# A change to a kernel

A Trainium2 kernel in raw Bass. Each change is traced through the code before it is run; then its result is given, and at the end why.

## The reference

~~~python
import numpy as np
import jax
import jax.numpy as jnp
def _softmax(x, axis=-1):
    return jax.nn.softmax(x, axis=axis)
def _gelu(x):
    return jax.nn.gelu(x, approximate=True)
def _silu(x):
    return jax.nn.silu(x)
def _sigmoid(x):
    return jax.nn.sigmoid(x)
def _layernorm(x, axis=-1, eps=1e-5):
    m = jnp.mean(x, axis=axis, keepdims=True)
    v = jnp.var(x, axis=axis, keepdims=True)
    return (x - m) / jnp.sqrt(v + eps)
def _scatter_add(tgt, idx, src, axis=0):
    return tgt.at[idx].add(src)
def _segment_sum(src, seg, n):
    return jax.ops.segment_sum(src, seg, n)
kernel_name = 'mk_adj_resnorm_d1_adj_256_312fcc'
def setup_inputs(seed: int = 0):
    np.random.seed(seed)
    _w = jnp.asarray
    def _rec_inputs():
        import jax
        import jax.numpy as jnp
        _gk = jax.random.key(seed)
        x = -0.0005207 + 1.001 * jax.random.normal(jax.random.fold_in(_gk, 1), (8192, 256), jnp.float32)
        _w = (1.0 + jnp.arange(8192, dtype=jnp.float32)) ** -0.5
        _w = _w / _w.mean()
        _pij = jnp.clip(0.00390625 * _w[:, None] * _w[None, :], 0.0, 1.0)
        _a = jax.random.uniform(jax.random.fold_in(_gk, 2), (8192, 8192)) < _pij
        adj = _a.astype(jnp.int32)
        return x, adj
    x, adj = _rec_inputs()
    def _L0_gnn_setup():
        import jax, jax.numpy as jnp
        import numpy as np
        N_NODES = 8192
        IN_F = 256
        OUT_F = 256
        ALPHA = 0.2
        key = jax.random.key(seed)
        k1, k2, k3, k4 = jax.random.split(key, 4)
        X = jax.random.normal(k1, (N_NODES, IN_F), dtype=jnp.float32)
        A = jax.random.randint(k2, (N_NODES, N_NODES), 0, 2, dtype=jnp.int32)
        W = jax.random.normal(k3, (OUT_F, IN_F), dtype=jnp.float32) * (1.0 / np.sqrt(IN_F))
        r = jax.random.normal(k4, (2 * OUT_F, 1), dtype=jnp.float32)
        return {'X': X, 'A': A, 'W': W, 'r': r}
    _L0_gnn_all = _L0_gnn_setup()
    _L0_gnn_in = {k: v for k, v in _L0_gnn_all.items() if k in ('W', 'r', )}
    del _L0_gnn_all
    return {
        "x": x,
        "adj": adj,
        "L0_gnn_W": _L0_gnn_in["W"],
        "L0_gnn_r": _L0_gnn_in["r"],
    }
def reference(x, adj, L0_gnn_W, L0_gnn_r):
    import jax
    import jax.numpy as jnp
    def _L0_gnn_ref(X, A, W, r):
        import jax, jax.numpy as jnp
        import numpy as np
        N_NODES = 8192
        IN_F = 256
        OUT_F = 256
        ALPHA = 0.2
        Wh = X @ W.T
        F_out = Wh.shape[-1]
        r_src = r[:F_out, 0]
        r_dst = r[F_out:, 0]
        s_i = Wh @ r_src
        s_j = Wh @ r_dst
        e = s_i[:, None] + s_j[None, :]
        e = jnp.where(e >= 0, e, ALPHA * e)
        e = jnp.where(A == 0, -jnp.inf, e)
        attention = jax.nn.softmax(e, axis=1)
        output = attention @ Wh
        return jax.nn.gelu(output, approximate=False)
    x = _layernorm(x + _L0_gnn_ref(x, adj, L0_gnn_W, L0_gnn_r), axis=-1)
    return x
_drawn_inputs = setup_inputs
def setup_inputs(seed=0):
    import zlib
    import numpy as np
    out = dict(_drawn_inputs(seed))
    spreads = {}
    factors = {}
    for name, (base, spread) in spreads.items():
        noise = np.random.default_rng([zlib.crc32(name.encode()), seed]).standard_normal(out[name].shape)
        drawn = base * np.exp(spread * noise) if base else spread * noise
        out[name] = jnp.asarray(drawn.astype(out[name].dtype))
    for name, factor in factors.items():
        out[name] = (out[name] * factor).astype(out[name].dtype)
    return out
~~~

## The kernel

This version passes the check below.

~~~python
import concourse.bass as bass
from concourse import mybir
from contextlib import ExitStack
F32 = mybir.dt.float32
I32 = mybir.dt.int32
ALU = mybir.AluOpType
ACT = mybir.ActivationFunctionType
AX = mybir.AxisListType
P = 128
ALPHA = 0.2
EPS = 1e-5
BANK = 512
def general_path(nc, x, adj, W, r, out, taken=None):
    N, FIN = x.shape
    FOUT = W.shape[0]
    NT = N // P
    KT = FIN // P
    OT = FOUT // P
    GRP = BANK // P
    NG = NT // GRP
    ctx = ExitStack()
    with ctx:
        def sb(name, shape, dt=F32):
            return ctx.enter_context(nc.sbuf_tensor("g_" + name, shape, dt))
        def pb(name, shape):
            return ctx.enter_context(nc.psum_tensor("g_" + name, shape, F32))
        def sem(name):
            return ctx.enter_context(nc.semaphore("g_" + name))
        ident = sb("ident", [P, P])
        ones = sb("ones", [P, P])
        w_in = sb("w_in", [P, OT, FIN])
        r_in = sb("r_in", [P, 2 * OT])
        w_ext = sb("w_ext", [P, KT, FOUT + 2])
        x_in = sb("x_in", [P, FIN])
        xT = sb("xT", [P, KT, P])
        Wh = sb("Wh", [P, NT, FOUT + 1])
        S = sb("S", [P, NT, 2])
        diag = sb("diag", [P, P])
        s_row = sb("s_row", [P, N])
        s_min = sb("s_min", [P, 1])
        A = sb("A", [P, N], I32)
        E = sb("E", [P, N])
        row_max = sb("row_max", [P, 3])
        ET = sb("ET", [P, 2, BANK])
        den = sb("den", [P, 1])
        xres = sb("xres", [P, FIN])
        h = sb("h", [P, FOUT])
        y = sb("y", [P, FOUT])
        o = sb("o", [P, FOUT])
        mv = sb("mv", [P, 2])
        rstd = sb("rstd", [P, 1])
        expo = sb("expo", [P, 1])
        ps_t = [pb(f"ps_t{i}", [P, BANK]) for i in range(2)]
        ps_a = pb("ps_a", [P, BANK])
        ps_b = pb("ps_b", [P, BANK])
        s_w = sem("w_loaded")
        s_const = sem("const_ready")
        s_wT = sem("w_transposed")
        s_wTc = sem("w_copied")
        s_wr = sem("w_r_product")
        s_ext = sem("w_ext_ready")
        s_x = sem("x_loaded")
        s_xT = sem("x_transposed")
        s_xTc = sem("x_copied")
        s_wh = sem("wh_product")
        s_whc = sem("wh_stored")
        s_dg = sem("diag_ready")
        s_bc = sem("row_broadcast")
        s_row_ok = sem("row_stored")
        s_dve = sem("vector_step")
        s_adj = sem("adj_loaded")
        s_lg = sem("logits_ready")
        s_exp = sem("exp_done")
        s_pm = sem("weights_masked")
        s_tr = sem("weights_transposed")
        s_cp = sem("transposed_copied")
        s_mm = sem("product_done")
        s_xr = sem("xres_loaded")
        s_h = sem("h_ready")
        s_g = sem("gelu_done")
        s_y = sem("variance_ready")
        s_rs = sem("rstd_ready")
        s_o = sem("out_ready")
        s_st = sem("out_stored")
        block = ctx.enter_context(nc.Block())
        def branch(eng, body):
            if taken is None:
                body()
            else:
                flag = eng.value_load(taken[0:1, 0:1], min_val=0, max_val=1)
                with eng.If(flag == 0):
                    body()
        @block.sync
        def _(sp):
            def body():
                for count in (s_st,):
                    sp.sem_inc(count, 1)
                sp.dma_start(w_in[:], W.rearrange("(t p) k -> p t k", p=P)).then_inc(s_w, 16)
                sp.dma_start(r_in[:], r.rearrange("(u p) a -> p (u a)", p=P),
                             allow_slow_non_contiguous=True).then_inc(s_w, 16)
                with sp.Fori(0, NT) as t:
                    sp.wait_ge(s_xT, t + 1)
                    sp.dma_start(x_in[:], x[bass.ts(t, P), :]).then_inc(s_x, 16)
                with sp.Fori(0, NT) as t:
                    sp.wait_ge(s_pm, t + 1)
                    sp.dma_start(A[:], adj[bass.ts(t, P), :]).then_inc(s_adj, 16)
                    sp.wait_ge(s_o, t + 1)
                    sp.dma_start(xres[:], x[bass.ts(t, P), :]).then_inc(s_xr, 16)
                    sp.wait_ge(s_o, t + 1 + 1)
                    sp.dma_start(out[bass.ts(t, P), :], o[:]).then_inc(s_st, 16)
                sp.wait_ge(s_st, 16 * NT + 1)
            branch(sp, body)
        @block.gpsimd
        def _(pool):
            def body():
                nc.gpsimd.memset(ident[:], 0.0).then_inc(s_const, 1)
                nc.gpsimd.memset(ones[:], 1.0).then_inc(s_const, 1)
                nc.gpsimd.memset(expo[:], -0.5).then_inc(s_const, 1)
                nc.gpsimd.memset(Wh[:, :, FOUT:FOUT + 1], 1.0).then_inc(s_const, 1)
                pool.wait_ge(s_const, 4)
                nc.gpsimd.affine_select(out=ident[:], in_=ident[:], compare_op=ALU.not_equal, fill=1.0,
                                        base=0, pattern=[[-1, P]], channel_multiplier=1).then_inc(s_const, 1)
                with pool.Fori(0, NT) as t:
                    pool.wait_ge(s_y, t + 1)
                    nc.gpsimd.tensor_tensor(rstd[:], mv[:, 1:2], expo[:], ALU.pow).then_inc(s_rs, 1)
            branch(pool, body)
        @block.scalar
        def _(act):
            def body():
                for count in (s_whc, s_row_ok, s_cp,):
                    act.sem_inc(count, 1)
                for g in range(KT):
                    act.wait_ge(s_wT, g + 1)
                    nc.scalar.copy(w_ext[:, g, 0:FOUT], ps_t[g % 2][:, 0:FOUT]).then_inc(s_wTc, 1)
                act.wait_ge(s_wr, 1)
                nc.scalar.copy(w_ext[:, :, FOUT:FOUT + 2],
                               ps_a[:, 0:2 * KT].rearrange("p (k c) -> p k c", c=2)).then_inc(s_ext, 1)
                with act.Fori(0, NT) as t:
                    act.wait_ge(s_xT, t + 1 + 1)
                    nc.scalar.copy(xT[:], ps_t[0][:, 0:FIN].rearrange("p (k m) -> p k m", m=P)).then_inc(s_xTc, 1)
                    act.wait_ge(s_wh, t + 1)
                    nc.scalar.copy(Wh[:, t, 0:FOUT], ps_a[:, 0:FOUT])
                    nc.scalar.copy(S[:, t, :], ps_a[:, FOUT:FOUT + 2]).then_inc(s_whc, 1)
                with act.Fori(0, NT) as t:
                    act.wait_ge(s_bc, t + 1 + 1)
                    nc.scalar.copy(s_row[:, bass.ts(t, P)], ps_b[:, 0:P]).then_inc(s_row_ok, 1)
                with act.Fori(0, NT) as t:
                    act.wait_ge(s_lg, t + 1)
                    nc.scalar.activation(E[:], E[:], ACT.Exp).then_inc(s_exp, 1)
                    for g in range(NG):
                        act.wait_ge(s_tr, NG * t + (g + 1) + 1)
                        if g >= 2:
                            act.wait_ge(s_mm, NG * t + (g - 1))
                        nc.scalar.copy(ET[:, g % 2, :], ps_t[g % 2][:]).then_inc(s_cp, 1)
                    act.wait_ge(s_h, t + 1 + 1)
                    nc.scalar.activation(y[:], h[:], ACT.Gelu).then_inc(s_g, 1)
            branch(act, body)
        @block.vector
        def _(dve):
            def body():
                for count in (s_pm, s_h, s_o,):
                    dve.sem_inc(count, 1)
                with dve.Fori(0, NT) as t:
                    dve.wait_ge(s_const, 5)
                    dve.wait_ge(s_whc, NT + 1)
                    dve.wait_ge(s_bc, t + 1)
                    nc.vector.tensor_scalar(diag[:], ident[:], S[:, t, 1:2], None, ALU.mult).then_inc(s_dg, 1)
                dve.wait_ge(s_row_ok, NT + 1)
                nc.vector.tensor_reduce(s_min[:], s_row[:], AX.X, ALU.min).then_inc(s_dve, 1)
                dve.wait_ge(s_dve, 1)
                with dve.Fori(0, NT) as t:
                    STEPS = 14
                    count = [0]
                    def link(ins):
                        count[0] += 1
                        ins.then_inc(s_dve, 1)
                        dve.wait_ge(s_dve, STEPS * t + (1 + count[0]))
                    dve.wait_ge(s_adj, 16 * t + 16)
                    dve.wait_ge(s_tr, NG * t + 1)
                    link(nc.vector.tensor_scalar(E[:], s_row[:], s_min[:], None, ALU.subtract))
                    link(nc.vector.scalar_tensor_tensor(out=E[:], in0=A[:], scalar=0.0, in1=E[:],
                                                        op0=ALU.not_equal, op1=ALU.mult))
                    link(nc.vector.tensor_reduce(row_max[:, 0:1], E[:], AX.X, ALU.max))
                    link(nc.vector.tensor_scalar(row_max[:, 1:2], row_max[:, 0:1], s_min[:], S[:, t, 0:1],
                                                 ALU.add, ALU.add))
                    link(nc.vector.scalar_tensor_tensor(out=row_max[:, 2:3], in0=row_max[:, 1:2], scalar=ALPHA,
                                                        in1=row_max[:, 1:2], op0=ALU.mult, op1=ALU.max))
                    link(nc.vector.tensor_scalar(E[:], s_row[:], S[:, t, 0:1], None, ALU.add))
                    link(nc.vector.scalar_tensor_tensor(out=E[:], in0=E[:], scalar=ALPHA, in1=E[:],
                                                        op0=ALU.mult, op1=ALU.max))
                    nc.vector.tensor_scalar(E[:], E[:], row_max[:, 2:3], 1.0, ALU.subtract, ALU.min).then_inc(s_lg, 1)
                    dve.wait_ge(s_exp, t + 1)
                    nc.vector.scalar_tensor_tensor(out=E[:], in0=A[:], scalar=0.0, in1=E[:],
                                                   op0=ALU.not_equal, op1=ALU.mult).then_inc(s_pm, 1)
                    dve.wait_ge(s_mm, NG * t + NG)
                    link(nc.vector.reciprocal(den[:], ps_a[:, FOUT:FOUT + 1]))
                    nc.vector.tensor_scalar(h[:], ps_a[:, 0:FOUT], den[:], None, ALU.mult).then_inc(s_h, 1)
                    dve.wait_ge(s_g, t + 1)
                    dve.wait_ge(s_xr, 16 * t + 16)
                    link(nc.vector.tensor_tensor(y[:], y[:], xres[:], ALU.add))
                    link(nc.vector.tensor_reduce(mv[:, 0:1], y[:], AX.X, ALU.add))
                    link(nc.vector.tensor_scalar(mv[:, 0:1], mv[:, 0:1], 1.0 / FOUT, None, ALU.mult))
                    link(nc.vector.tensor_scalar(y[:], y[:], mv[:, 0:1], None, ALU.subtract))
                    link(nc.vector.tensor_tensor(h[:], y[:], y[:], ALU.mult))
                    link(nc.vector.tensor_reduce(mv[:, 1:2], h[:], AX.X, ALU.add))
                    nc.vector.tensor_scalar(mv[:, 1:2], mv[:, 1:2], 1.0 / FOUT, EPS, ALU.mult, ALU.add).then_inc(s_y, 1)
                    dve.wait_ge(s_rs, t + 1)
                    dve.wait_ge(s_st, 16 * t + 1)
                    nc.vector.tensor_scalar(o[:], y[:], rstd[:], None, ALU.mult).then_inc(s_o, 1)
                    assert count[0] == STEPS
            branch(dve, body)
        @block.tensor
        def _(pe):
            def body():
                for count in (s_xT, s_bc, s_tr,):
                    pe.sem_inc(count, 1)
                pe.wait_ge(s_w, 32)
                pe.wait_ge(s_const, 5)
                for k in range(KT):
                    for t in range(OT):
                        last = nc.tensor.transpose(ps_t[k % 2][:, bass.ts(t, P)], w_in[:, t, bass.ts(k, P)], ident[:])
                    last.then_inc(s_wT, 1)
                for k in range(KT):
                    for t in range(OT):
                        last = nc.tensor.matmul(ps_a[:, 2 * k:2 * k + 2], w_in[:, t, bass.ts(k, P)], r_in[:].rearrange("p (s t) -> p t s", t=OT)[:, t, :],
                                                start=(t == 0), stop=(t == OT - 1))
                last.then_inc(s_wr, 1)
                pe.wait_ge(s_wTc, KT)
                pe.wait_ge(s_ext, 1)
                with pe.Fori(0, NT) as t:
                    pe.wait_ge(s_x, 16 * t + 16)
                    for k in range(KT):
                        last = nc.tensor.transpose(ps_t[0][:, bass.ts(k, P)], x_in[:, bass.ts(k, P)], ident[:])
                    last.then_inc(s_xT, 1)
                    pe.wait_ge(s_xTc, t + 1)
                    pe.wait_ge(s_whc, t + 1)
                    for k in range(KT):
                        last = nc.tensor.matmul(ps_a[:, 0:FOUT + 2], xT[:, k, :], w_ext[:, k, :],
                                                start=(k == 0), stop=(k == KT - 1))
                    last.then_inc(s_wh, 1)
                with pe.Fori(0, NT) as t:
                    pe.wait_ge(s_dg, t + 1)
                    pe.wait_ge(s_row_ok, t + 1)
                    nc.tensor.matmul(ps_b[:, 0:P], ones[:], diag[:], start=True, stop=True).then_inc(s_bc, 1)
                with pe.Fori(0, NT) as t:
                    pe.wait_ge(s_pm, t + 1 + 1)
                    pe.wait_ge(s_h, t + 1)
                    for g in range(NG + 1):
                        if g < NG:
                            if g < 2:
                                pe.wait_ge(s_cp, NG * t + 1)
                            else:
                                pe.wait_ge(s_cp, NG * t + (g - 1) + 1)
                            for i in range(GRP):
                                last = nc.tensor.transpose(ps_t[g % 2][:, bass.ts(i, P)],
                                                           E[:, bass.ts(g * GRP + i, P)], ident[:])
                            last.then_inc(s_tr, 1)
                        if g > 0:
                            pe.wait_ge(s_cp, NG * t + g + 1)
                            for i in range(GRP):
                                n = (g - 1) * GRP + i
                                last = nc.tensor.matmul(ps_a[:, 0:FOUT + 1], ET[:, (g - 1) % 2, bass.ts(i, P)],
                                                        Wh[:, n, :], start=(n == 0), stop=(n == NT - 1))
                            last.then_inc(s_mm, 1)
            branch(pe, body)
def kernel(**inputs):
    import numpy as np
    import concourse.bacc as bacc
    from concourse import mybir as mb
    from concourse.bass_utils import run_bass_kernel_spmd as run
    nc = bacc.Bacc("TRN2", target_bir_lowering=False, num_devices=1)
    arrays, args = {}, []
    for name in ("x", "adj", "L0_gnn_W", "L0_gnn_r"):
        a = np.ascontiguousarray(inputs[name])
        arrays[f"in_{name}"] = a
        args.append(nc.dram_tensor(f"in_{name}", a.shape, mb.dt.from_np(a.dtype), kind="ExternalInput").ap())
    out = nc.dram_tensor("out", inputs["x"].shape, mb.dt.float32, kind="ExternalOutput").ap()
    general_path(nc, *args, out)
    got = run(nc, [arrays], core_ids=[0])
    return got.results[0]["out"]
~~~

## The check

Each version is built for the chip and then run in the instruction-level simulator with its race detector on. The run must end, and the outputs must be finite and agree with the reference within bounds. A version can fail by a data race, a semaphore race, a deadlock, NaN or inf, wrong values, a read of memory that it has not written, or a refusal by the build. The simulator fills memory that was never written with NaN and refuses most reads of bytes that still belong to an earlier tile. The race detector takes semaphore waits and drains, with what follows from them, as order. Queue order serves between TensorE's matmuls and transposes, except in the row-tile case below; on another engine it does not order a compute instruction's write after an earlier compute instruction's read, whatever the distance. It also counts as data races, when nothing orders them, two engines on one PSUM bank and 32-partition quadrant, reads included; two matmuls from different row tiles of one tiling mode into one bank and quadrant; and two Pool instructions in which different Q7 cores both read or both write the same 16 partitions, the cores being counted from each operand's start partition. A wait on an engine's compute instruction covers its earlier compute instructions. Most reads of SBUF or PSUM bytes last written under another tensor's name are refused, padding included.

## Change 1, to the kernel above

~~~diff
--- before.py
+++ after.py
@@ -9,7 +9,483 @@
 P = 128
 ALPHA = 0.2
 EPS = 1e-5
+REDUCE_MAX = bass.bass_isa.ReduceOp.max
 BANK = 512
+BF16 = mybir.dt.bfloat16
+F32R = mybir.dt.float32r
+U32 = mybir.dt.uint32
+LEVEL = 60.0
+MAX_SPREAD = 120.0
+MAX_S = 100.0
+MAX_WH = 1e6
+GATE = 1e37
+def narrow_path(nc, x, adj, W, r, out, w_rows, taken):
+    N, FIN = x.shape
+    FOUT = W.shape[0]
+    NC = N // P
+    NB = N // BANK
+    NAH = NB // 2
+    RT = BANK // P
+    PC = 8
+    CP = NC // PC
+    GP = CP // 2
+    GB = GP * PC
+    KT = FIN // P
+    OT = FOUT // P
+    HC = FOUT + 2
+    ctx = ExitStack()
+    with ctx:
+        def sb(name, shape, dt=F32):
+            return ctx.enter_context(nc.sbuf_tensor(name, shape, dt))
+        def sem(name):
+            return ctx.enter_context(nc.semaphore(name))
+        ident = sb("ident", [P, P])
+        w_in = sb("w_in", [P, OT, FIN])
+        r_in = sb("r_in", [P, 2 * OT])
+        w_ext = sb("w_ext", [P, KT, FOUT + 2])
+        Pw = [sb(f"Pw{i}", [P, 2, BANK]) for i in range(4)]
+        x_in = Pw[2][:].rearrange("p i (r f) -> p i r f", f=FIN)
+        xT = Pw[3]
+        S = sb("S", [P, NC, 2])
+        V = sb("V", [P, NC])
+        X = sb("X", [P, NC])
+        Rc = sb("Rc", [P, NC])
+        Rt = sb("Rt", [NC, P])
+        wh_max = sb("wh_max", [P, NC])
+        red = sb("red", [P, 3])
+        top = sb("top", [P, 3])
+        neg_M = sb("neg_M", [P, 1])
+        shift = sb("shift", [P, 1])
+        fits = sb("fits", [P, 5])
+        s_i_cut = sb("s_i_cut", [P, NC])
+        WV_hi = sb("WV_hi", [P, NC, HC], F32R)
+        WV_lo = sb("WV_lo", [P, NC, FOUT], F32R)
+        adj_in = sb("adj_in", [P, 2, 16, 256], BF16)
+        mask = sb("mask", [P, 4, BANK], U32)
+        R_row = sb("R_row", [P, 2, BANK])
+        P_hi = sb("P_hi", [P, 2, 2, BANK], F32R)
+        P_lo = sb("P_lo", [P, 2, 2, BANK], F32R)
+        x_res = sb("x_res", [P, RT, FIN])
+        y = sb("y", [P, RT, FOUT])
+        den = sb("den", [P, RT])
+        rden = sb("rden", [P, RT])
+        stats = sb("stats", [P, RT, 6])
+        mv = sb("mv", [P, RT, 2])
+        consts = sb("powers", [P, 3, RT])
+        var_e = sb("var_e", [P, RT])
+        rstd = sb("rstd", [P, RT])
+        n_mean = sb("n_mean", [P, RT])
+        bias = sb("bias", [P, RT])
+        spare = sb("spare", [P, 1])
+        acc = [ctx.enter_context(nc.psum_tensor(f"acc{i}", [P, RT, BANK], F32)) for i in range(2)]
+        ps_xT = [acc[0][:, 0, :], acc[0][:, 1, :]]
+        ps_wh = [acc[1][:, i, 0:FOUT + 2] for i in range(4)]
+        mask16 = mask[:].bitcast(BF16).rearrange("p b (i r) -> p b r i", r=2)
+        hi_read = P_hi[:].bitcast(F32)
+        WV_hi_read = WV_hi[:].bitcast(F32)
+        s_w = sem("w_loaded")
+        s_const = sem("const_ready")
+        s_wT = sem("w_transposed")
+        s_wTc = sem("w_copied")
+        s_wr = sem("w_r_product")
+        s_x = [sem(f"x_loaded{i}") for i in range(2)]
+        s_xT = sem("x_transposed")
+        s_xTc = sem("x_copied")
+        s_wh = sem("wh_product")
+        s_v = sem("v_ready")
+        s_hi0 = sem("wv_hi_ready")
+        s_lo0 = sem("wv_lo_ready")
+        s_vh = sem("v_hi_ready")
+        s_vl = sem("v_lo_ready")
+        s_red = sem("local_maxima")
+        s_top = sem("global_maxima")
+        s_dve = sem("vector_step")
+        s_cut = sem("s_i_cut_ready")
+        s_flag = sem("flag_ready")
+        s_Rc = sem("r_columns_ready")
+        s_Rt = sem("r_transposed")
+        s_Rtc = sem("r_copied")
+        s_Rst = sem("r_rows_stored")
+        s_Rld = [sem(f"r_row_loaded{i}") for i in range(2)]
+        s_adj = [sem(f"adj_loaded{i}") for i in range(2)]
+        s_gate = sem("adj_gated")
+        s_mask = sem("mask_transposed")
+        s_p = sem("weights_ready")
+        s_hi = sem("hi_ready")
+        s_lo = sem("lo_ready")
+        s_free = sem("group_multiplied")
+        s_den = sem("denominator_ready")
+        s_rden = sem("rden_ready")
+        s_g = sem("gelu_done")
+        s_xr = sem("xres_loaded")
+        s_y = sem("y_ready")
+        s_bn = sem("stats_ready")
+        s_mv = sem("moments_ready")
+        s_pool = sem("pool_step")
+        s_bias = sem("scale_bias_ready")
+        s_o = sem("out_ready")
+        s_st = sem("out_stored")
+        block = ctx.enter_context(nc.Block())
+        x_m = x.rearrange("(a m q r) f -> m a q (r f)", a=4, m=NC // 2, q=32, r=2)
+        x_t = x.rearrange("(ah u g p r) f -> ah r u g p f", ah=NAH, u=RT, g=4, p=32, r=2)
+        out_t = out.rearrange("(ah u g p r) f -> ah r u g p f", ah=NAH, u=RT, g=4, p=32, r=2)
+        adj_p = adj.rearrange("(ah g p r) (aj c f) -> ah r c aj p g f", ah=NAH, g=16, p=32, r=2, aj=4, c=PC)
+        def applies(eng, body):
+            eng.wait_ge(s_flag, 1)
+            flag = eng.value_load(taken[0:1, 0:1], min_val=0, max_val=1)
+            with eng.If(flag == 1):
+                body()
+        @block.sync
+        def _(sp):
+            sp.sem_inc(s_st, 1)
+            sp.dma_start(w_in[:], W.rearrange("(t p) k -> p t k", p=P)).then_inc(s_w, 16)
+            sp.dma_start(r_in[:], r.rearrange("(u p) a -> p (u a)", p=P),
+                         allow_slow_non_contiguous=True).then_inc(s_w, 16)
+            with sp.Fori(0, NC // 4) as mm:
+                for i in range(2):
+                    sp.wait_ge(s_xT, 2 * mm + (i + 1))
+                    sp.dma_start(Pw[2][:, i, :], x_m[2 * mm + i]).then_inc(s_x[i], 16)
+            def main():
+                sp.wait_ge(s_Rtc, 1)
+                rows = w_rows.rearrange("(a b) (g p) -> (b g) a p", a=4, p=32)
+                sp.dma_start(rows, Rt[:].rearrange("k (a p) -> k a p", a=4)).then_inc(s_Rst, 16)
+                sp.wait_ge(s_Rst, 16)
+                def load_rows(ah, r_):
+                    sp.dma_start(R_row[:, r_, :], w_rows[2 * ah + r_].partition_broadcast(P)).then_inc(s_Rld[r_], 16)
+                def load_x(ah, r_):
+                    for u in range(RT):
+                        sp.dma_start(x_res[:, u, :], x_t[ah, r_, u]).then_inc(s_xr, 16)
+                def store(ah, r_):
+                    sp.wait_ge(s_o, 8 * ah + (4 * r_ + 4))
+                    for u in reversed(range(RT)):
+                        sp.dma_start(out_t[ah, r_, u], y[:, u, :]).then_inc(s_st, 16)
+                load_rows(0, 0)
+                load_rows(0, 1)
+                load_x(0, 0)
+                with sp.Fori(0, NAH - 1) as ah:
+                    sp.wait_ge(s_p, 2 * GB * ah + GB)
+                    load_rows(ah + 1, 0)
+                    sp.wait_ge(s_y, 2 * ah + 1)
+                    load_x(ah, 1)
+                    store(ah, 0)
+                    sp.wait_ge(s_p, 2 * GB * ah + 2 * GB)
+                    load_rows(ah + 1, 1)
+                    sp.wait_ge(s_y, 2 * ah + 2)
+                    load_x(ah + 1, 0)
+                    store(ah, 1)
+                sp.wait_ge(s_y, NB - 1)
+                load_x(NAH - 1, 1)
+                store(NAH - 1, 0)
+                store(NAH - 1, 1)
+                sp.wait_ge(s_st, 16 * RT * NB + 1)
+            applies(sp, main)
+        @block.gpsimd
+        def _(pool):
+            def load(ah, r_, cp, i):
+                for a in range(4):
+                    pool.dma_start(adj_in[32 * a:32 * a + 32, i], adj_p[ah, r_, 2 * cp + i, a]).then_inc(s_adj[i], 16)
+            nc.gpsimd.memset(ident[:], 0.0).then_inc(s_const, 1)
+            pool.wait_ge(s_const, 1)
+            nc.gpsimd.affine_select(out=ident[:], in_=ident[:], compare_op=ALU.not_equal, fill=1.0,
+                                    base=0, pattern=[[-1, P]], channel_multiplier=1).then_inc(s_const, 1)
+            load(0, 0, 0, 0)
+            load(0, 0, 0, 1)
+            for i, value in enumerate((-0.5, EPS, -1.0)):
+                nc.gpsimd.memset(consts[:, i, :], value).then_inc(s_const, 1)
+            pool.wait_ge(s_red, 3)
+            nc.gpsimd.partition_all_reduce(top[:], red[:], P, REDUCE_MAX).then_inc(s_top, 1)
+            def main():
+                def residual(e):
+                    pool.wait_ge(s_g, 4 * e + 12)
+                    pool.wait_ge(s_xr, 16 * RT * e + 16 * RT)
+                    nc.gpsimd.tensor_tensor(y[:], y[:], x_res[:], ALU.add).then_inc(s_y, 1)
+                def scale_bias(e):
+                    pool.wait_ge(s_mv, e + 1)
+                    nc.gpsimd.tensor_tensor(var_e[:], mv[:, :, 1], consts[:, 1, :], ALU.add).then_inc(s_pool, 1)
+                    nc.gpsimd.tensor_tensor(n_mean[:], mv[:, :, 0], consts[:, 2, :], ALU.mult).then_inc(s_pool, 1)
+                    pool.wait_ge(s_pool, 3 * e + 2)
+                    nc.gpsimd.tensor_tensor(rstd[:], var_e[:], consts[:, 0, :], ALU.pow).then_inc(s_pool, 1)
+                    pool.wait_ge(s_pool, 3 * e + 3)
+                    nc.gpsimd.tensor_tensor(bias[:], n_mean[:], rstd[:], ALU.mult).then_inc(s_bias, 1)
+                def block_loads(ah, r_, first=0, one_before=True, two_before=True):
+                    t = 2 * ah + r_
+                    for c in range(first, PC):
+                        pool.wait_ge(s_mask, PC * t + (c - 1))
+                        load(ah, r_, c // 2, c % 2)
+                        if two_before and c == 0:
+                            scale_bias(t - 2)
+                        if one_before and c == 4:
+                            residual(t - 1)
+                block_loads(0, 0, first=2, one_before=False, two_before=False)
+                block_loads(0, 1, two_before=False)
+                with pool.Fori(1, NAH) as ah:
+                    for r_ in range(2):
+                        block_loads(ah, r_)
+                scale_bias(NB - 2)
+                residual(NB - 1)
+                scale_bias(NB - 1)
+            applies(pool, main)
+        @block.scalar
+        def _(act):
+            act.sem_inc(s_g, 2 * RT)
+            for k in range(KT):
+                act.wait_ge(s_wT, k + 1)
+                nc.scalar.copy(w_ext[:, k, 0:FOUT], ps_xT[k % 2][:, 0:FOUT]).then_inc(s_wTc, 1)
+            act.wait_ge(s_wr, 1)
+            nc.scalar.copy(w_ext[:, :, FOUT:FOUT + 2],
+                           acc[1][:, 0, 0:2 * KT].rearrange("p (k c) -> p k c", c=2)).then_inc(s_wTc, 1)
+            with act.Fori(0, NC // 4) as mm:
+                for i in range(2):
+                    act.wait_ge(s_xT, 2 * mm + (i + 3))
+                    nc.scalar.copy(xT[:, i, :], ps_xT[i]).then_inc(s_xTc, 1)
+                for q in range(4):
+                    k = 4 * mm + q
+                    act.wait_ge(s_wh, k + 1)
+                    nc.scalar.activation(V[:, bass.ds(k, 1)], ps_wh[q][:, FOUT + 1:FOUT + 2], ACT.Exp,
+                                         scale=ALPHA).then_inc(s_v, 1)
+                    act.wait_ge(s_v, k + 1)
+                    nc.scalar.activation(WV_hi[:, k, 0:FOUT], ps_wh[q][:, 0:FOUT], ACT.Copy,
+                                         scale=V[:, bass.ds(k, 1)]).then_inc(s_hi0, 1)
+            nc.scalar.copy(WV_hi[:, :, FOUT], V[:]).then_inc(s_vh, 1)
+            def gate(i, u):
+                part = adj_in[:, i, 4 * u:4 * u + 4, :]
+                nc.scalar.activation(part, part, ACT.Abs, scale=GATE).then_inc(s_gate, 1)
+            act.wait_ge(s_adj[0], 64)
+            for u in range(GP):
+                gate(0, u)
+            act.wait_ge(s_cut, 1)
+            nc.scalar.activation(X[:], S[:, :, 1], ACT.Exp, bias=shift[:], scale=1.0 - ALPHA)
+            nc.scalar.activation(Rc[:].rearrange("p (h r g) -> p h g r", h=2, r=2),
+                                 s_i_cut[:].rearrange("p (h g r) -> p h g r", h=2, r=2),
+                                 ACT.Exp, bias=shift[:], scale=ALPHA - 1.0).then_inc(s_Rc, 1)
+            act.wait_ge(s_Rt, 1)
+            nc.scalar.copy(Rt[:], acc[0][0:NC, 0, 0:P]).then_inc(s_Rtc, 1)
+            def main():
+                def piece(ah, r_, cp, i, ahead=True, gelu=False, norm=False):
+                    t = 2 * ah + r_
+                    if ahead:
+                        act.wait_ge(s_adj[1 - i], 64 * (PC // 2 * t + cp) + 64 * (1 + i))
+                    for u in range(GP):
+                        G = GB * t + GP * (2 * cp + i) + u
+                        if ahead:
+                            gate(1 - i, u)
+                        act.wait_ge(s_p, G + 1)
+                        act.wait_ge(s_free, G + 1)
+                        nc.scalar.copy(P_hi[:, u % 2], Pw[u][:]).then_inc(s_hi, 1)
+                        if gelu:
+                            if u == 0:
+                                act.wait_ge(s_rden, t)
+                                act.wait_ge(s_st, 16 * RT * (t - 1) + 1)
+                            nc.scalar.activation(y[:, u, :], acc[1 - r_][:, u, 0:FOUT], ACT.Gelu,
+                                                 scale=rden[:, u:u + 1]).then_inc(s_g, 1)
+                        if norm:
+                            if u == 0:
+                                act.wait_ge(s_bias, t)
+                            nc.scalar.activation(y[:, u, :], y[:, u, :], ACT.Identity, scale=rstd[:, u:u + 1],
+                                                 bias=bias[:, u:u + 1]).then_inc(s_o, 1)
+                def row_block(ah, r_, before=True, last=False):
+                    piece(ah, r_, 0, 0)
+                    piece(ah, r_, 0, 1, gelu=before)
+                    with act.Fori(1, PC // 2 - 1) as cp:
+                        piece(ah, r_, cp, 0)
+                        piece(ah, r_, cp, 1)
+                    piece(ah, r_, PC // 2 - 1, 0)
+                    piece(ah, r_, PC // 2 - 1, 1, norm=before, ahead=not last)
+                row_block(0, 0, before=False)
+                row_block(0, 1)
+                with act.Fori(1, NAH - 1) as ah:
+                    for r_ in range(2):
+                        row_block(ah, r_)
+                row_block(NAH - 1, 0)
+                row_block(NAH - 1, 1, last=True)
+                act.wait_ge(s_rden, NB)
+                act.wait_ge(s_st, 16 * RT * (NB - 1) + 1)
+                for u in range(RT):
+                    nc.scalar.activation(y[:, u, :], acc[1][:, u, 0:FOUT], ACT.Gelu,
+                                         scale=rden[:, u:u + 1]).then_inc(s_g, 1)
+                act.wait_ge(s_bias, NB)
+                for u in range(RT):
+                    nc.scalar.activation(y[:, u, :], y[:, u, :], ACT.Identity, scale=rstd[:, u:u + 1],
+                                         bias=bias[:, u:u + 1]).then_inc(s_o, 1)
+            applies(act, main)
+        @block.vector
+        def _(dve):
+            dve.sem_inc(s_lo0, 4)
+            with dve.Fori(0, NC // 4) as mm:
+                for q in range(4):
+                    k = 4 * mm + q
+                    dve.wait_ge(s_hi0, k + 1)
+                    nc.vector.tensor_copy(S[:, k, :], ps_wh[q][:, FOUT:FOUT + 2])
+                    nc.vector.tensor_reduce(wh_max[:, bass.ds(k, 1)], ps_wh[q][:, 0:FOUT], AX.X, ALU.max,
+                                            apply_absolute_value=True)
+                    nc.vector.scalar_tensor_tensor(out=WV_lo[:, k, :], in0=ps_wh[q][:, 0:FOUT],
+                                                   scalar=V[:, bass.ds(k, 1)],
+                                                   in1=WV_hi_read[:, k, 0:FOUT],
+                                                   op0=ALU.mult, op1=ALU.subtract).then_inc(s_lo0, 1)
+            dve.wait_ge(s_lo0, NC + 4)
+            nc.vector.tensor_reduce(red[:, 0:1], S[:, :, 1], AX.X, ALU.max).then_inc(s_red, 1)
+            nc.vector.tensor_reduce(red[:, 1:2], S[:, :, 1], AX.X, ALU.min, negate=True).then_inc(s_red, 1)
+            nc.vector.tensor_reduce(red[:, 2:3], wh_max[:], AX.X, ALU.max).then_inc(s_red, 1)
+            dve.wait_ge(s_vh, 1)
+            nc.vector.tensor_tensor(WV_hi[:, :, FOUT + 1], V[:], WV_hi_read[:, :, FOUT], ALU.subtract).then_inc(s_vl, 1)
+            dve.wait_ge(s_top, 1)
+            nc.vector.tensor_scalar(neg_M[:], top[:, 0:1], -1.0, None, ALU.mult).then_inc(s_dve, 1)
+            nc.vector.tensor_scalar(shift[:], top[:, 0:1], -1.0, LEVEL, ALU.mult, ALU.add).then_inc(s_dve, 1)
+            dve.wait_ge(s_dve, 2)
+            nc.vector.tensor_scalar(s_i_cut[:], S[:, :, 0], neg_M[:], None, ALU.max).then_inc(s_cut, 1)
+            nc.vector.tensor_scalar(fits[:, 0:1], top[:, 0:1], top[:, 1:2], MAX_SPREAD, ALU.add, ALU.is_le).then_inc(s_dve, 1)
+            nc.vector.tensor_scalar(fits[:, 1:3], top[:, 0:2], MAX_S, None, ALU.is_le).then_inc(s_dve, 1)
+            nc.vector.tensor_scalar(fits[:, 3:4], top[:, 2:3], MAX_WH, None, ALU.is_le).then_inc(s_dve, 1)
+            dve.wait_ge(s_dve, 5)
+            nc.vector.tensor_reduce(fits[:, 4:5], fits[:, 0:4], AX.X, ALU.min).then_inc(s_dve, 1)
+            dve.wait_ge(s_dve, 6)
+            nc.vector.tensor_copy(taken[0:1, 0:1], fits[0:1, 4:5]).then_inc(s_flag, 1)
+            def main():
+                def transpose_piece(n, i, first):
+                    dve.wait_ge(s_gate, 4 * n + 4)
+                    if not first:
+                        dve.wait_ge(s_p, GP * n)
+                    nc.vector.transpose(mask[:].rearrange("p b (g n) -> p g b n", n=32),
+                                        adj_in[:, i].bitcast(U32).rearrange("p g (b n) -> p g b n", n=32)).then_inc(s_mask, 1)
+                def weights(n, r_, cp, i, u, first):
+                    if not first:
+                        dve.wait_ge(s_lo, GP * n + (u - 3))
+                    for par in range(2):
+                        k = CP * (2 * cp + i) + 2 * u + par
+                        last = nc.vector.scalar_tensor_tensor(out=Pw[u][:, par, :], in0=R_row[:, r_, :],
+                                                              scalar=X[:, bass.ds(k, 1)], in1=mask16[:, u, par, :],
+                                                              op0=ALU.max, op1=ALU.min)
+                    last.then_inc(s_p, 1)
+                def low_part(G, u):
+                    dve.wait_ge(s_hi, G + 1)
+                    dve.wait_ge(s_free, G + 1)
+                    nc.vector.tensor_tensor(P_lo[:, u % 2], Pw[u][:], hi_read[:, u % 2],
+                                            ALU.subtract).then_inc(s_lo, 1)
+                def piece(ah, r_, cp, i, first=False, den_of=None, stats_of=None):
+                    t = 2 * ah + r_
+                    n = PC * t + 2 * cp + i
+                    transpose_piece(n, i, first)
+                    if not first:
+                        low_part(GP * n - 1, GP - 1)
+                    dve.wait_ge(s_mask, n + 1)
+                    for u in range(GP):
+                        weights(n, r_, cp, i, u, first)
+                        if u > 0:
+                            low_part(GP * n + (u - 1), u - 1)
+                        if den_of is not None and u == 1:
+                            dve.wait_ge(s_free, GB * den_of + GB + 2)
+                            nc.vector.tensor_reduce(den[:], acc[1 - r_][:, :, FOUT:HC], AX.X, ALU.add).then_inc(s_den, 1)
+                        if den_of is not None and u == 2:
+                            dve.wait_ge(s_den, den_of + 1)
+                            nc.vector.reciprocal(rden[:], den[:]).then_inc(s_rden, 1)
+                        if stats_of is not None and u == 0:
+                            dve.wait_ge(s_y, stats_of + 1)
+                            for v in range(RT):
+                                last = nc.vector.bn_stats(stats[:, v, :], y[:, v, :])
+                            last.then_inc(s_bn, 1)
+                        if stats_of is not None and u == 1:
+                            dve.wait_ge(s_bn, stats_of + 1)
+                            nc.vector.tensor_copy(spare[:], stats[:, 0, 0:1])
+                            for v in range(RT):
+                                last = nc.vector.bn_aggr(mv[:, v, :], stats[:, v, :])
+                            last.then_inc(s_mv, 1)
+                def row_block(ah, r_, before=True):
+                    t = 2 * ah + r_
+                    e = t - 1 if before else None
+                    dve.wait_ge(s_Rld[r_], 16 * ah + 16)
+                    piece(ah, r_, 0, 0, first=not before, den_of=e)
+                    piece(ah, r_, 0, 1)
+                    with dve.Fori(1, PC // 2 - 1) as cp:
+                        piece(ah, r_, cp, 0)
+                        piece(ah, r_, cp, 1)
+                    piece(ah, r_, PC // 2 - 1, 0, stats_of=e)
+                    piece(ah, r_, PC // 2 - 1, 1)
+                row_block(0, 0, before=False)
+                row_block(0, 1)
+                with dve.Fori(1, NAH) as ah:
+                    for r_ in range(2):
+                        row_block(ah, r_)
+                low_part(GB * NB - 1, GP - 1)
+                dve.wait_ge(s_free, GB * NB + 2)
+                nc.vector.tensor_reduce(den[:], acc[1][:, :, FOUT:HC], AX.X, ALU.add).then_inc(s_den, 1)
+                dve.wait_ge(s_den, NB)
+                nc.vector.reciprocal(rden[:], den[:]).then_inc(s_rden, 1)
+                dve.wait_ge(s_y, NB)
+                for v in range(RT):
+                    last = nc.vector.bn_stats(stats[:, v, :], y[:, v, :])
+                last.then_inc(s_bn, 1)
+                dve.wait_ge(s_bn, NB)
+                for v in range(RT):
+                    last = nc.vector.bn_aggr(mv[:, v, :], stats[:, v, :])
+                last.then_inc(s_mv, 1)
+            applies(dve, main)
+        @block.tensor
+        def _(pe):
+            pe.sem_inc(s_xT, 2)
+            pe.sem_inc(s_free, 2)
+            pe.wait_ge(s_w, 32)
+            pe.wait_ge(s_const, 2)
+            for k in range(KT):
+                for t in range(OT):
+                    last = nc.tensor.transpose(ps_xT[k % 2][:, bass.ts(t, P)], w_in[:, t, bass.ts(k, P)], ident[:])
+                last.then_inc(s_wT, 1)
+            for k in range(KT):
+                for t in range(OT):
+                    last = nc.tensor.matmul(acc[1][:, 0, 2 * k:2 * k + 2], w_in[:, t, bass.ts(k, P)],
+                                            r_in[:].rearrange("p (s t) -> p t s", t=OT)[:, t, :],
+                                            start=(t == 0), stop=(t == OT - 1))
+            last.then_inc(s_wr, 1)
+            pe.wait_ge(s_wTc, KT + 1)
+            with pe.Fori(0, NC // 4) as mm:
+                for i in range(2):
+                    pe.wait_ge(s_x[i], 16 * mm + 16)
+                    for r_ in range(2):
+                        for k in range(KT):
+                            last = nc.tensor.transpose(ps_xT[i][:, bass.ts(KT * r_ + k, P)],
+                                                       x_in[:, i, r_, bass.ts(k, P)], ident[:])
+                    last.then_inc(s_xT, 1)
+                for i in range(2):
+                    pe.wait_ge(s_xTc, 2 * mm + (i + 1))
+                    for r_ in range(2):
+                        q = 2 * i + r_
+                        pe.wait_ge(s_lo0, 4 * mm + (q + 1))
+                        for k in range(KT):
+                            last = nc.tensor.matmul(ps_wh[q], xT[:, i, bass.ts(KT * r_ + k, P)], w_ext[:, k, :],
+                                                    start=(k == 0), stop=(k == KT - 1))
+                        last.then_inc(s_wh, 1)
+            pe.wait_ge(s_Rc, 1)
+            nc.tensor.transpose(acc[0][0:NC, 0, 0:P], Rc[:], ident[:]).then_inc(s_Rt, 1)
+            def main():
+                pe.wait_ge(s_vl, 1)
+                pe.wait_ge(s_Rtc, 1)
+                def piece(ah, r_, c, first=False, final=False):
+                    for u in range(GP):
+                        G = GB * (2 * ah + r_) + GP * c + u
+                        pe.wait_ge(s_hi, G + 1)
+                        for par in range(2):
+                            k = CP * c + 2 * u + par
+                            for v in range(RT):
+                                nc.tensor.matmul(acc[r_][:, v, 0:HC], P_hi[:, u % 2, par, bass.ts(v, P)],
+                                                 WV_hi[:, k, :], start=(first and u == 0 and par == 0),
+                                                 stop=False)
+                                nc.tensor.matmul(acc[r_][:, v, 0:FOUT], P_hi[:, u % 2, par, bass.ts(v, P)],
+                                                 WV_lo[:, k, :], start=False, stop=False)
+                        pe.wait_ge(s_lo, G + 1)
+                        for par in range(2):
+                            k = CP * c + 2 * u + par
+                            for v in range(RT):
+                                last = nc.tensor.matmul(acc[r_][:, v, 0:HC], P_lo[:, u % 2, par, bass.ts(v, P)],
+                                                        WV_hi[:, k, :], start=False,
+                                                        stop=(final and u == GP - 1 and par == 1))
+                        last.then_inc(s_free, 1)
+                with pe.Fori(0, NAH) as ah:
+                    for r_ in range(2):
+                        pe.wait_ge(s_g, 8 * ah + (4 * r_ + 4))
+                        piece(ah, r_, 0, first=True)
+                        with pe.Fori(1, PC - 1) as c:
+                            piece(ah, r_, c)
+                        piece(ah, r_, PC - 1, final=True)
+            applies(pe, main)
 def general_path(nc, x, adj, W, r, out, taken=None):
     N, FIN = x.shape
     FOUT = W.shape[0]
@@ -263,6 +739,11 @@
                                                         Wh[:, n, :], start=(n == 0), stop=(n == NT - 1))
                             last.then_inc(s_mm, 1)
             branch(pe, body)
+def layer(nc, x, adj, W, r, out):
+    w_rows = nc.dram_tensor("w_rows", (x.shape[0] // BANK, BANK), F32).ap()
+    with nc.sbuf_tensor("taken", [1, 1], I32) as taken:
+        narrow_path(nc, x, adj, W, r, out, w_rows, taken)
+        general_path(nc, x, adj, W, r, out, taken)
 def kernel(**inputs):
     import numpy as np
     import concourse.bacc as bacc
@@ -275,6 +756,6 @@
         arrays[f"in_{name}"] = a
         args.append(nc.dram_tensor(f"in_{name}", a.shape, mb.dt.from_np(a.dtype), kind="ExternalInput").ap())
     out = nc.dram_tensor("out", inputs["x"].shape, mb.dt.float32, kind="ExternalOutput").ap()
-    general_path(nc, *args, out)
+    layer(nc, *args, out)
     got = run(nc, [arrays], core_ids=[0])
     return got.results[0]["out"]
~~~

### Trace

1. The diff, in order.
 - Constants: LEVEL, the limits, GATE 1e37.
 - `narrow_path`: new tensors, `acc[0]` and `acc[1]` (4 banks each), about 40 semaphores, and programs for five engines. Each ends in `applies`, which reads `taken`.
 - `layer`: adds `w_rows` in DRAM and `taken` in SBUF, then calls both paths.
 - `kernel`: calls `layer`.
 - Sizes: NC=64, NB=16, NAH=8, PC=8, CP=8, GP=4, GB=32, HC=258.

2. SBUF space, bytes per partition.
 - Up to `w_ext`: 512+2048+16+2064=4640. With Pw (16384): 21024.
 - S, V, X, Rc, Rt, wh_max, s_i_cut add 2304: 23328. red through fits add 52: 23380.
 - WV_hi 66048 and WV_lo 65536: 154964. adj_in 16384, mask 8192, R_row 4096: 183636.
 - P_hi and P_lo 16384, x_res and y 8192: 208212. Small tail 276 and taken 4: 208492.
 - The SBUF page leaves about 208 KiB, so about 4,300 are free, and padding small tiles to 32 bytes costs a few hundred. PSUM is exactly 8 banks, released before `general_path`. It fits.

3. Setup loop.
 - PE writes bank `ps_wh[q]` after `s_lo0 >= 4*mm+q+1`. With initial 4, k=4 needs 5, which is WV_lo of k=0. DVE reads the bank only after `s_hi0 >= k+1`, past both ACT reads.
 - `s_xT` starts at 2. ACT waits 3 at mm=0,i=0 and 5 at mm=1,i=0; that transpose follows the mm=0 matmuls in TensorE order, so xT may be rewritten. SP waits 3 before reloading x slot 0. No conflict.

4. Do the node orders agree?
 - `x_m` puts node a*2048+m*64+2q+r at partition 32a+q, chunk k=2m+r.
 - After the 32x32 uint32 transpose, `mask16[32a+n,u,par]` stands for column a*2048+c*256+64u+2n+par, and k=8c+2u+par gives the same node.
 - Rc is ordered (h r g). `w_rows` row a*4+h*2+r equals 2*ah+r. Entry g*32+p matches adj rows and `out_t`. Agreed.

5. The arithmetic.
 - Leaky exp is exp(.2 s_i)·V_j·max(exp(.8(s_i+s_j)),1). X and R carry one common shift, so max(R,X)·V is proportional to it.
 - Cutting s_i at -M changes nothing where every sum is non-positive. The largest value is exp(60-.2M), far below 1e37, so `min` with the gate keeps or zeroes it.
 - V_hi and V_lo occupy columns 256 and 257, and den sums both. Only lo·lo is dropped.

6. Group ring.
 - `s_free` starts at 2. ACT and DVE wait G+1, so group G-2 is multiplied before slot u%2 is rewritten. That PE step waited `s_lo`, so the P_hi read by DVE is done too.
 - Pw[u] waits `s_lo >= G-3`, which is low_part(G-4). The mask rewrite waits `s_p >= 4n`. Final G=511: PE ends at 514, which DVE awaits.

7. adj slots.
 - Pool loads piece n after `s_mask >= n-1`, when piece n-2 was transposed. ACT waits `64*(4t+cp)+64*(1+i)`: t=0, cp=0 gives 64 on slot 1, then 128 on slot 0. Transpose n waits `s_gate >= 4n+4`.
 - Each slot has its own semaphore and its next load follows full landing, as the DMA page demands of shared counts. The last piece has `ahead=False`, so no missing load is awaited.

8. Can the epilogue deadlock?
 - In block t, DVE waits `s_free >= 32t+2` at piece 0,u=1. The last low_part of t-1 ran at that piece's head, so PE can finish. rden follows at u=2; gelu is in piece 1.
 - The residual is in Pool after load c=4 and statistics are in piece 6. `scale_bias(t-1)` sits at Pool's block t+1, c=0, gated by `s_mask >= 8t+7`. Piece 6 has transposed by then, and ACT's norm waits `s_bias >= t` in piece 7. No cycle.
 - At t=15 the post-loop `scale_bias(NB-2)` supplies it.

9. SP in trip ah waits `s_p` 64ah+32, loads row 0, waits `s_y` 2ah+1, loads x, then stores after `s_o` 8ah+4. Row slot 1 is needed only at block 2ah+3, after that store's norm in block 2ah+1. Last trips: `s_y` 15, `s_o` 60 and 64, `s_st` 1025 = 16·64+1. Gelu at t waits 64(t-1)+1, so y was stored.

10. Reads without a visible neighbouring wait.
 - X has no increment, yet Rc's later increment covers it: `s_Rc`, `s_Rt`, `s_Rtc`, `s_Rst`, `s_Rld`, then DVE.
 - Pool's `consts` are covered by all_reduce, `s_top`, `s_flag`.
 - WV_hi reaches PE by `s_vh` and `s_vl`, WV_lo by `s_flag`.
 - PE rewrites `acc[r_]` at `s_g >= 4t+4`, which is gelu of t-2.
 - rstd and bias rewrites follow `s_mv`, behind gelu(e), behind norm(e-1).

11. If `fits` is 0, no wait on `s_adj[1]` runs and `general_path` reuses those bytes. Is that branch taken? s_j has spread about 16, so max plus negated min is estimated near 120, close to MAX_SPREAD. The printed lines do not settle it, nor what Block exit waits for. With the flag at 1, all narrow loads are awaited and general bodies are skipped.

12. Legality: the int32-to-bf16 cast is issued from Pool; Pool touches no PSUM; PSUM outputs are fp32; each matmul stays in one bank with at most 258 columns. DMAs such as `x_m` pair [4,32,512] with [128,512], equal in elements. The Trainium skill does not say whether the builder minds.

13. Forecast: no ordering fault in the narrow path. The riskiest access is the `acc` rewrite against gelu, closed by `pe.wait_ge(s_g, 8 * ah + (4 * r_ + 4))`. The remaining risk is the unawaited load on the fallback branch, plus builder rules. A pass is expected.

Verdict before the run: it passes the check (chance of passing: 75 in 100).

### Result

The version passed the check.

## Why change 1 passed

A near version failed with a data race:

~~~text
PsumBankConflict: PSUM bank conflict (core 0): DVE READ(acc1) and the earlier Activation READ(acc1) both use PSUM bank 4, partitions 0-31, and nothing orders them: the earlier instruction is Activation instruction #6 and engine DVE is only synchronized with Activation instructions through #4.
Prior Instruction I-816 : ACT Activation out=[dt.float32@V_set:R[Activation_tmp_814][[64, 128], [1, 1]]] in=[dt.float32@acc1_set+257:[[2048, 128], [1, 1]], 0, 0.2, 0] func=ActivationFunctionType.Exp  update:S[v_ready]++1
Current Instruction I-1946 : DVE TensorCopy out=[dt.float32@S_set:R[DVE_tmp_1951][[128, 128], [1, 2]]] in=[dt.float32@acc1_set+256:[[2048, 128], [1, 2]]] 
~~~

From that version to this one (the hunks that bear on the fault; 8 others are left out):

~~~diff
--- before.py
+++ after.py
@@ -315,9 +315,8 @@
                 for q in range(4):
                     k = 4 * mm + q
-                    dve.wait_ge(s_wh, k + 1)
+                    dve.wait_ge(s_hi0, k + 1)
                     nc.vector.tensor_copy(S[:, k, :], ps_wh[q][:, FOUT:FOUT + 2])
                     nc.vector.tensor_reduce(wh_max[:, bass.ds(k, 1)], ps_wh[q][:, 0:FOUT], AX.X, ALU.max,
                                             apply_absolute_value=True)
-                    dve.wait_ge(s_hi0, k + 1)
                     nc.vector.scalar_tensor_tensor(out=WV_lo[:, k, :], in0=ps_wh[q][:, 0:FOUT],
                                                    scalar=V[:, bass.ds(k, 1)],
~~~

Five setup instructions on ACT and DVE read the same bank of `acc[1]` for each chunk: ACT's Exp and Copy, and DVE's reads into `S`, `wh_max` and `WV_lo`. In this version `dve.wait_ge(s_hi0, k + 1)` stands before `nc.vector.tensor_copy(S[:, k, :], ps_wh[q][:, FOUT:FOUT + 2])`. `s_hi0` is raised by ACT's Copy into `WV_hi`, which follows the Exp, so DVE starts after both ACT reads. ACT's next chunk uses another bank, and PE refills a bank only after `s_lo0`.

The near version waited only on `s_wh` there and put the `s_hi0` wait after the copy and the reduce. Both engines were released by one matmul. The message names that pair: Activation I-816, the Exp reading `acc1_set+257`, against DVE TensorCopy I-1946 reading `acc1_set+256`, bank 4, partitions 0-31.

The rule comes from the stated check and the message: two engines on one PSUM bank and quadrant need an order, reads included. The PSUM page agrees, measuring errors for ScalarE-read with VectorE-read. The near version on a chip was not run. The 8 other hunks between the two versions are not printed here.

The trace in hindsight. The forecast was right. Step 3 decided it: "DVE reads the bank only after `s_hi0 >= k+1`, past both ACT reads" is the line that separates the versions, though step 13 ranks another access as riskiest. Recounted: 208492 bytes leave about 4,300 of about 212,800; k=4 waits for 5 on `s_lo0`; G=511 ends at 514; `s_st` ends at 1025.

The result settles the builder doubts of step 12 and the space fit of step 2, whose padding figure was a guess. Step 11 rests on an estimate near 120: the result does not print which branch ran, so the unawaited slot 1 load on the fallback remains open if the flag was 1.

To carry over. When ScalarE and VectorE both consume one matmul result, check that the second engine's first read of that PSUM bank waits on the first engine's last read, not merely on the matmul; reads alone conflict.
